# A change to a kernel

A Trainium2 kernel in raw Bass. Each change is traced through the code before it is run; then its result is given, and at the end why.

## The inputs

From the reference program:

~~~python
kernel_name = 'mk_conv_attn_hybrid_d4_conv_nhwc128_r2_65a61b'
~~~

The reference program's inputs, by name, type and shape:

~~~text
x: float32 [2, 32, 32, 64]
L0_conv_w_in: float32 [256, 64]
L0_conv_conv_w: float32 [128, 1, 3, 3]
L0_conv_conv_b: float32 [128]
L0_conv_x_proj_w: float32 [4, 40, 128]
L0_conv_dt_w: float32 [4, 128, 8]
L0_conv_dt_b: float32 [4, 128]
L0_conv_A_logs: float32 [512, 16]
L0_conv_Ds: float32 [512]
L0_conv_ln_w: float32 [128]
L0_conv_ln_b: float32 [128]
L0_conv_w_out: float32 [64, 128]
L1_conv_Wf: float32 [64, 64]
L1_conv_bf: float32 [64]
L1_conv_Wi: float32 [64, 64]
L1_conv_bi: float32 [64]
L1_conv_Wd: float32 [64, 64]
L1_conv_bd: float32 [64]
L1_conv_A_real: float32 [32, 7, 7]
L1_conv_A_imag: float32 [32, 7, 7]
L1_conv_B_real: float32 [32, 7, 7]
L1_conv_B_imag: float32 [32, 7, 7]
L2_attn_w_in: float32 [384, 64]
L2_attn_w_out: float32 [64, 128]
L2_attn_b_out: float32 [64]
L2_attn_ln_w: float32 [64]
L2_ffn_router_w: float32 [64, 8]
L2_ffn_router_b: float32 [8]
L2_ffn_expert_w: float32 [8, 64, 64]
L2_ffn_expert_b: float32 [8, 64]
L3_attn_v_matrix: float32 [4, 8, 1, 64, 64]
L3_attn_q_matrix: float32 [4, 8, 1, 64, 64]
L3_ffn_sigma: float32 [16]
L3_ffn_phi: float32 [2048, 16]
L3_ffn_M_u: float32 [4, 3, 64, 64]
L3_ffn_M_phi_plus: float32 [4, 16, 64, 64]
L3_ffn_M_phi_minus: float32 [4, 16, 64, 64]
L3_ffn_log_weights: float32 [4]
L3_ffn_gumbel: float32 [4]
~~~

## The kernel

This version passes the check below. Parts that the changes do not touch are left out, as marked.

~~~python
from contextlib import ExitStack
import numpy as np
import concourse.bass as bass
from concourse import mybir
F32 = mybir.dt.float32
F32R = mybir.dt.float32r
ALU = mybir.AluOpType
ACT = mybir.ActivationFunctionType
AX = mybir.AxisListType
ADD, SUB, MUL, MAX, MIN = ALU.add, ALU.subtract, ALU.mult, ALU.max, ALU.min
P = 128
B, H, W, C = 2, 32, 32, 64
L = H * W
HALF = L // 2
DI, NS, RANK = 128, 16, 8
DIRS = (1, 2, 3, 0)
ND = len(DIRS)
BLOCKS = ND * B
UNITS = BLOCKS * NS
PAIRS = UNITS // 2
C2 = C // 2
KK = 49
HEADS, DH = 4, 32
TILES = 8
UN = TILES * B
E = 8
LAYERS, LH = 4, 8
KF = 16
TAPS = 3
TOE = 2 * HALF + 1
SPANS = ((0, 64), (64, 128), (128, 256), (256, 512))
LOG_RATE_MAX, STEP_MIN = 69.0, 1e-28
_o = 0
CONST = {}
# ... lines 35 to 38 left out
NCONST = _o
NFIRST = CONST["low"][1]
V_CONVB, V_D, V_LNW, V_LNB, V_BF, V_BI, V_BD, V_BOUT, NVEC = 0, 1, 5, 6, 7, 9, 11, 13, 14
R_LNW, R_RB, R_LW, R_GU, NROW = 0, 64, 72, 76, 80
STEPS = {
# ... lines 44 to 51 left out
def wait(engine, sem, value):
    if isinstance(value, int) and value <= 0:
        return
    engine.wait_ge(sem, value)
def program(nc, x_cm, consts, vec, rows, w_in, conv_w, w_dt, w_bc, par, w_out, w_gate, ab, dft,
            w_qv, w_k, w_attn, w_router, w_expert, b_expert, v_t, q_t, phi, sigma, m_phi, m_u, out):
    with ExitStack() as ctx:
        def sb(name, shape, dtype=F32):
            return ctx.enter_context(nc.sbuf_tensor(name, shape, dtype))
        sems = {}
        def sig(name):
            if name not in sems:
                sems[name] = ctx.enter_context(nc.semaphore(name))
            return sems[name]
        steps_made = {engine: 0 for engine in STEPS}
        def step_of(name):
            return next((engine, names.index(name) + 1) for engine, names in STEPS.items() if name in names)
        def reach(name):
            engine, value = step_of(name)
            steps_made[engine] += 1
            assert steps_made[engine] == value, name
            return sig(engine + "_steps")
        def after(name):
            engine, value = step_of(name)
            return sig(engine + "_steps"), value
        ps = ctx.enter_context(nc.psum_tensor("ps", [P, 8, HALF], F32))
        def banks(a, n=2):
            return ps[:, a:a + n, :].rearrange("p a n -> p (a n)")
# ... lines 80 to 86 left out
        def con(name):
            return cst[:, CONST[name][0]:CONST[name][1]]
        ident = con("ident")
        sel = sb("sel", [P, NS, P], F32R)
        PAD, FRONT, STACKED = 34 * 34, 22 * DI, 2 * HALF
# ... lines 92 to 94 left out
        AREA = 36 * L - 640
        DECAYS, STATES, PRODS, COPIES = 3, 4, 3, 3
        LAG = 2
        area = sb("area", [P, AREA])
        cut = [0]
        def take(n):
            a = cut[0]
            cut[0] += n
            assert cut[0] <= AREA, cut
            return area[:, a:a + n]
# ... lines 105 to 127 left out
        def c_raw(n):
            return rows_raw if n else y_first[:, 0:HALF]
# ... lines 130 to 156 left out
        cut[0] = KF * TOE + 4 * L
        v_sb = take(LAYERS * 256).rearrange("p (l n) -> p l n", l=LAYERS)
        q_sb = take(LAYERS * 4 * P).rearrange("p (l h m) -> p l h m", l=LAYERS, h=4)
        gates = take(6 * P)
        g_two = take(2 * P).rearrange("p (b m) -> p b m", b=B)
        scaled = area[:, cut[0] - L:cut[0]].rearrange("p (i m) -> p i m", i=8)
        t_sb = ln_q[:, 0:512]
        g_sb, is_sb, u_sb, wt_sb = (ln_q[:, 512 + P * a:512 + P * (a + 1)] for a in range(4))
        cut[0] = later
        w_work = take(2 * 256).rearrange("p (a n) -> p a n", a=2)
# ... lines 167 to 190 left out
        phi_dram = nc.dram_tensor("phi_scaled", [2 * KF, 640], F32)
        c_dram = nc.dram_tensor("c_rows", [BLOCKS, 2, NS, L], F32)
        def chainer(engine, sem):
            count = [0]
            def link(ins, hold=True):
                count[0] += 1
                ins.then_inc(sem, 1)
                if hold:
                    engine.wait_ge(sem, count[0])
            return link
        def block_of(u):
            n, i = divmod(u, NS)
            b, k = image_and_way(n)
            return n, b, k, i
        def image_and_way(n):
            b, at = divmod(n, ND)
            return b, (at + 3 * (b == 0)) % ND
        def half(ap, h):
            return ap[:, h * HALF:(h + 1) * HALF]
        def c_landed(engine, u):
            engine.wait_ge(sig(f"c_in_{u % COPIES}"), 16 * (u // COPIES + 1))
        def scan_order(t, k):
            if k == 3:
                return t
            if k == 1:
                return t[:, ::-1]
            turned = t.rearrange("p (h w) -> p w h", h=H)
            return turned if k == 0 else turned[:, ::-1, ::-1]
        def part(view, k, h):
            return half(view, h) if k % 2 else view[:, 16 * h:16 * h + 16, :]
        def lines(t, k):
            return t if k % 2 else t.rearrange("p (w h) -> p w h", w=W)
        EXTRA = {1: ("spec", 0), 2: ("spec", 1), 3: ("skip", 0), 5: ("var", 0)}
        JOB_BEFORE = {2: ("gate", 0)}
# ... lines 225 to 231 left out
        AIDED = [NS * _n + _i for _n in range(1, BLOCKS)
                 for _i in ((2, 6, 11) if _n < ND else (6, 11) if _n < BLOCKS - 1 else (6, 12))]
        LATE = [NS * _n + _i for _n in range(BLOCKS)
                for _i in ((2, 6, 8, 9, 10, 12) if _n == 0 else (2, 3, 4, 7, 8, 9, 12, 15) if _n < BLOCKS - 1 else (4, 15))]
        SKIP_AT = (8, UNITS // 2 + NS)
# ... lines 237 to 241 left out
        BANK = {turn: 2 * (at % 3) for at, turn in enumerate(slots)}
        BANK["z", 0], BANK["rows", 0], BANK["gate", 1] = 4, 2, 6
        FREED = {"z": "relu_ready", "b": "scanned", "a": "scanned", "soft": "delta_ready", "rows": "rows_rounded", "gate": "z_ready", "spec": "spec_out",
                 "skip": "skip_copied", "var": "var_logged", "proj": "proj_copied"}
        SERVED = {u - 3: turn for u, turn in JOB_BEFORE.items() if u > 2}
        OUT_AT, VAR_AT = BANK["b", UNITS - 3], BANK["b", UNITS - 2]
        def own_drives(u):
            return u - sum(v < u for v in AIDED)
        def drive_pair(u):
            return banks(BANK["b", u])
        def halves(t):
            return t[:, 0:HALF], t[:, HALF:L]
# ... lines 254 to 265 left out
            def pairs(t):
                return t.rearrange("p (r n) -> p r n", r=2)
            f, i, x, v, m, n, lg = (pairs(t) for t in (sp_f, sp_i, sp_x, sp_v, sp_m, sp_n, sp_a))
            def both(t):
                return t.unsqueeze(1).broadcast_to([P, 2, HALF])
            def tt(out, a, b, op, hold=True):
                link(dve.tensor_tensor(out, a, b, op), hold)
            def stt(out, a, scalar, b, op0, op1, hold=True):
                link(dve.scalar_tensor_tensor(out, a, scalar, b, op0, op1), hold)
# ... lines 275 to 330 left out
        def units(t):
            return t.rearrange("p (u c) -> p u c", u=UN)
        def over(t, n):
            return t.unsqueeze(2).broadcast_to([P, t.shape[1], n])
        tok_flat = tok[:].rearrange("p j n -> p (j n)")
        st_sum, st_var, st_rstd, st_dif = (small[:, a:a + UN] for a in (64, 80, 96, 112))
        bn = small[:, 256:352].rearrange("p (u s) -> p u s", u=UN)
        def norm_dve(dve, link, n, src, dst, by_half=None):
            for u in range(UN):
                if by_half and u % (UN // 2) == 0:
                    dve.wait_ge(sig(by_half), 1 + 2 * u // UN)
                ins = dve.bn_stats(bn[:, u, :], units(src)[:, u, :])
            link(ins)
            dve.tensor_tensor(st_sum, bn[:, :, 1], bn[:, :, 4], ADD)
            link(dve.tensor_tensor(st_dif, bn[:, :, 1], bn[:, :, 4], SUB), False)
            link(dve.tensor_tensor(st_var, bn[:, :, 2], bn[:, :, 5], ADD))
            link(dve.tensor_tensor(st_dif, st_dif, st_dif, MUL))
            dve.scalar_tensor_tensor(st_var, st_dif, C / 4, st_var, MUL, ADD).then_inc(sig("norm_var"), 1)
            link(dve.scalar_tensor_tensor(units(ln_c), over(st_sum, C), -0.5, units(src), MUL, ADD))
            dve.wait_ge(sig("norm_rstd"), n)
            for h in range(2):
                own = slice(h * UN // 2, (h + 1) * UN // 2)
                dve.tensor_tensor(units(dst)[:, own, :], units(ln_c)[:, own, :], over(st_rstd[:, own], C),
                                  MUL).then_inc(sig("normed"), 1)
        def norm_act(act, link, n):
            act.wait_ge(sig("norm_var"), n)
            link(act.activation(st_rstd, st_var, ACT.Ln, bias=eps5[:], scale=1.0 / C))
            act.activation(st_rstd, st_rstd, ACT.Exp, scale=-0.5).then_inc(sig("norm_rstd"), 1)
        def filtered(engine, p, g):
            s, t = divmod(g, 2)
            wait(engine, sig("convolved"), 4 * p + g + 1)
            if g == 0:
                wait(engine, sig("mixed"), 2 * p)
            b = 0 if engine is nc.scalar else 1
            dst = filt[64 * s:64 * s + 64, :, b, t * HALF:(t + 1) * HALF].rearrange("p a (y n) -> p y a n", y=2)
            src = ps[64 * b:64 * b + 64, 2 + 2 * (g % 2):4 + 2 * (g % 2), :].rearrange("p y (a n) -> p y a n", a=2)
            if b == 0:
                engine.activation(dst, src, ACT.Copy).then_inc(sig("filtered_0"), 1)
            else:
                engine.tensor_copy(dst, src).then_inc(sig("filtered_1"), 1)
        def filter_loop(engine, split_rows):
            def pair(p, parity, more):
                for g in range(4):
                    filtered(engine, p, g)
                    if more and g < 2:
                        split_rows(2 * p + 2 + g, 1 - parity, g)
            pair(0, 0, True)
            with engine.Fori(0, KF // 4 - 1) as twice:
                pair(2 * twice + 1, 1, True)
                pair(2 * twice + 2, 0, True)
            pair(KF // 2 - 1, 1, False)
        def copy_g(engine, l, copy, src):
            b = 0 if engine is nc.vector else 1
            engine.wait_ge(sig("g_done"), l + 1)
            own = slice(64 * b, 64 * b + 64)
            extra = () if b == 0 else (ACT.Copy,)
            for row in range(2):
                at = slice(64 * row, 64 * row + 64)
                copy(g_two[at, b, at], src[own, own], *extra)
            copy(g_sb[own, own], src[own, own], *extra).then_inc(sig(f"g_ready_{b}"), 1)
        def back(engine):
            engine.wait_ge(sig("mixed"), KF)
            h = 0 if engine is nc.scalar else 1
            dst = y_back[:, h * HALF:(h + 1) * HALF].rearrange("p (g n) -> p g n", n=P)[:, :, ::-1]
            src = ps[:, h, :].rearrange("p (g n) -> p g n", n=P)
            if h == 0:
                engine.activation(dst, src, ACT.Copy).then_inc(sig("back_0"), 1)
            else:
                engine.tensor_copy(dst, src).then_inc(sig("back_1"), 1)
        block = ctx.enter_context(nc.Block())
        @block.sync
        def _(sp):
            def load(name, dst, src):
                sp.dma_start(dst, src).then_inc(sig(name), 16)
            load("x_in", x_res[:], x_cm)
            load("w_in_in", w_in_sb, w_in)
            load("pair_in", cst[:, 0:NFIRST], consts[:, 0:NFIRST])
            load("conv_w_in", convw_b, conv_w.broadcast_to([P, 9 * DI]))
            load("w_dt_in", w_dt_sb, w_dt)
            load("vecs_in", vecs[:], vec)
            load("w_rows_in", w_rows, w_bc)
            load("par_in", par_sb[:], par)
            load("consts_in", cst[:, NFIRST:], consts[:, NFIRST:])
            load("rows_in", rowb[:], rows.broadcast_to([P, NROW]))
            load("filters_in", phi_sb, phi)
            load("filters_in", sig_sb[:, 0:1], sigma)
            load("out_gate_in", w_out_sb[:], w_out)
            load("out_gate_in", w_gate_sb[:], w_gate)
            load("out_gate_in", ab_sb, ab)
            load("out_gate_in", dft_sb[0:2 * KK, :, :], dft)
            sp.wait_ge(*after("phi_scaled"))
            sp.dma_start(phi_dram.ap(), phi_sb).then_inc(sig("phi_out"), 16)
            def c_rows_out(n):
                sp.wait_ge(sig("rows_rounded"), n + 1)
                src = c_raw(n)
                for what in ((0, 1) if n else (1,)):
                    for h in range(2):
                        at = 64 * what + 32 * h
                        sp.dma_start(c_dram.ap()[n, what, :, h * HALF:(h + 1) * HALF],
                                     src[at:at + NS, :]).then_inc(sig("c_rows_out"), 16)
            def b_row_in(v):
                at = AIDED.index(v)
                if at:
                    sp.wait_ge(sig("scanned"), AIDED[at - 1] + 1)
                n, i = divmod(v, NS)
                sp.wait_ge(sig("c_rows_out"), 32 + 64 * n)
                sp.dma_start(aid, c_dram.ap()[n, 0, i:i + 1, :].broadcast_to([P, L])).then_inc(sig("b_in"), 16)
# ... lines 438 to 450 left out
            for i in range(4):
                load("m_in", m_in[i], m_phi[:, i])
            load("linear_weights_in", v_sb, v_t)
            load("linear_weights_in", q_sb, q_t)
            sp.wait_ge(sig("joined"), 3)
# ... lines 456 to 465 left out
            for odd, cols in ((0, HALF), (1, HALF + 1)):
                src = bass.AP(phi_dram, 640 * odd + 1 - odd, [[1, P], [2 * 640, KF], [1, cols]])
                sp.dma_start(toep[:, :, odd * HALF:odd * HALF + cols], src).then_inc(sig("toep_in"), 16)
            for h in range(2):
                sp.wait_ge(sig("out_ready"), h + 1)
# ... lines 471 to 473 left out
        def _(pool):
# ... lines 475 to 491 left out
            def weigh(u):
                pool.wait_ge(sig("scanned"), u + 1)
                c_landed(pool, u)
                wait(pool, sig("summed"), u - PRODS + 1)
                k = block_of(u)[2]
                pool.tensor_tensor(scan_order(prod[:, u % PRODS, :], k), lines(state[:, u % STATES, :], k),
                                   lines(c_sb[:, u % COPIES, :], k), MUL).then_inc(sig("weighed"), 1)
            def soft_sum(n):
                b, k = image_and_way(n)
                pool.wait_ge(sig("delta_ready"), n + 1)
                wait(pool, sig("driven"), own_drives(NS * (n - 1)))
                pool.tensor_tensor(lines(u_in[:, n % 2, :], k), lines(delta[:, n % 2, :], k),
                                   scan_order(xc[:, b, :], k), MUL).then_inc(sig("u_ready"), 1)
            def aid_drive(v):
                n, at = v // NS, AIDED.index(v)
                pool.wait_ge(sig("u_ready"), n + 1)
                pool.wait_ge(sig("b_in"), 16 * (at + 1))
                pool.tensor_tensor(aid, aid, u_in[:, n % 2, :], MUL).then_inc(sig("pool_driven"), 1)
            def split_rows(n):
                pool.wait_ge(sig("rows_masked"), n)
                wait(pool, sig("b_spread"), own_drives(NS * (n - 1)))
                pool.tensor_tensor(b_rows[:, n % 2, :], rows_raw[0:64], rows_mask[0:64], ADD).then_inc(sig("rows_ready"), 1)
            def pair_sum(t, made):
                pool.wait_ge(sig("spec_act"), made)
                pool.tensor_tensor(t[:, 0:HALF], t[:, 0:HALF], t[:, HALF:L], ADD).then_inc(sig("spec_pool"), 1)
            def signed(dst, r):
                pool.tensor_scalar(dst[:, 0, :], spec[:, r, :], -1.0, None, MUL)
                pool.tensor_copy(dst[:, 1, :], spec[:, r, :]).then_inc(sig("signed"), 1)
            for u in range(UNITS - 1):
# ... lines 521 to 533 left out
                elif (n, i) == (3, 12):
                    pool.wait_ge(sig("spec_act"), 3)
                    for r in range(2):
                        ins = pool.tensor_tensor(spec[:, r, :], half(scales, 0), spec[:, r, :], MUL)
                    ins.then_inc(sig("spec_pool"), 1)
                elif (n, i) == (3, 14):
                    pool.wait_ge(sig("skip_copied"), 1)
# ... lines 541 to 577 left out
            def weights(k, a):
                if not isinstance(k, int) or k >= 2:
                    pool.wait_ge(sig("mixed"), k - 1)
                pool.tensor_copy(w_work[:, a:a + 1, :], w_seg[:, bass.ds(k, 1), :]).then_inc(sig("w_work_set"), 1)
# ... lines 582 to 588 left out
        def _(act):
# ... lines 590 to 597 left out
            def x_high(b):
                own = slice(64 * b, 64 * b + 64)
                act.activation(pads[b][own, 1:33, 1:33], x_norm[own].rearrange("p (h w) -> p h w", h=H),
                               ACT.Copy).then_inc(sig("x_high"), 1)
            x_high(0)
# ... lines 603 to 632 left out
            def rows_round(n):
                act.wait_ge(sig("rows_done"), n + 1)
                wait(act, sig("rows_ready"), n)
                if n == 0:
                    act.wait_ge(sig("rows_ready"), 1)
                    act.activation(c_raw(0)[64:128], ps[64:128, BANK["rows", 0], :], ACT.Copy).then_inc(sig("rows_rounded"), 1)
                    return
                wait(act, sig("c_rows_out"), 64 * n - 32)
                src = ps[:, BANK["rows", n], :]
                act.activation(rows_raw, src, ACT.Copy)
                act.activation(high(rows_high[0:64]), src[0:64], ACT.Copy).then_inc(sig("rows_rounded"), 1)
            def rows_masked(n):
                act.wait_ge(sig("rows_rounded"), n + 1)
                act.activation(rows_mask[0:64], rows_high[0:64], ACT.Copy, scale=con("low")[0:64]).then_inc(sig("rows_masked"), 1)
# ... lines 647 to 659 left out
            def conv_out(b):
                for h in range(2 - b):
                    act.wait_ge(sig("conv_done"), 1 + h + 2 * b)
                    own = slice(h * HALF, (h + 1) * HALF) if b == 0 else slice(0, L)
                    act.activation(xc[:, b, own], banks((0, 6)[b])[:, own], ACT.Silu,
                                   bias=vecs[:, V_CONVB:V_CONVB + 1]).then_inc(sig("xc_ready"), 1)
            act.wait_ge(sig("par_neg"), 1)
# ... lines 667 to 679 left out
            def gate_out(b):
                act.wait_ge(sig("gate_done"), b + 1)
                act.activation(z_gate[:, b, :], banks(BANK["gate", b]), ACT.Silu).then_inc(sig("z_ready"), 1)
# ... lines 683 to 709 left out
            def weigh_ident():
                act.wait_ge(*after("picked"))
                for i in range(8):
                    ins = act.activation(scaled[:, i, :], ident, ACT.Copy, scale=small[:, 56 + i:57 + i])
                ins.then_inc(sig("scaled_set"), 1)
            def first_image(step):
                if step == 0:
# ... lines 717 to 789 left out
            for h in range(2):
                act.wait_ge(sig("y_var"), h + 1)
                own = half(rstd, h)[64:128]
                link(act.activation(own, ps[64:128, VAR_AT + h, :], ACT.Ln, bias=eps5[64:128]))
                act.activation(own, own, ACT.Exp, scale=-0.5).then_inc(sig("y_rstd"), 1)
            act.wait_ge(sig("gn_var"), 2)
            link(act.activation(small[:, 4:5], small[:, 3:4], ACT.Ln, bias=eps5[:]))
            act.activation(small[:, 5:6], small[:, 4:5], ACT.Exp, scale=-0.5).then_inc(sig("gn_rstd"), 1)
            def pairs(t):
                return t.rearrange("p (r n) -> p r n", r=2)
            act.preload_act_table_set("sigmoid_and_others")
            for g, (dst, col) in enumerate(((sp_f, None), (sp_i, V_BI))):
                act.wait_ge(sig("gates_done"), 2 + g)
                for r in range(2):
                    bias = small[:, 26 + r:27 + r] if col is None else vecs[:, col + r:col + r + 1]
                    ins = act.activation(pairs(dst)[:, r, :], ps[:, 2 * g + r, :], ACT.Sigmoid, bias=bias)
                ins.then_inc(sig("gates_out"), 1)
            act.preload_act_table_set("natural_log_exp_and_others")
            act.wait_ge(sig("gates_done"), 4)
            for r in range(2):
                bias = vecs[:, V_BD + r:V_BD + r + 1]
                ins = act.activation(pairs(sp_a)[:, r, :], ps[:, 4 + r, :], ACT.Abs, bias=bias)
            ins.then_inc(sig("gates_out"), 1)
            act.wait_ge(sig("trace_set"), 1)
            act.activation(sp_o, sp_d, ACT.Square).then_inc(sig("trace_sq"), 1)
# ... lines 815 to 817 left out
            def span_out(i):
                act.wait_ge(sig("m_summed"), i + 1)
                act.activation(w_seg.rearrange("p k (g e) -> p k g e", g=4)[:, :, 3 - i, :],
                               banks(6).rearrange("p (k e) -> p k e", k=KF), ACT.Copy).then_inc(sig("m_added"), 1)
# ... lines 822 to 834 left out
            def to_tokens(n, dst, first=2):
                for h in range(2):
                    act.wait_ge(sig("turned"), 2 * n - 1 + h)
                    act.activation(dst[:, h * HALF:(h + 1) * HALF], ps[:, first + h, :],
                                   ACT.Copy).then_inc(sig("turned_out"), 1)
            to_tokens(1, tok_flat)
            norm_act(act, link, 1)
            span_out(3)
            to_tokens(2, xn_t, 0)
            act.wait_ge(*after("k_max"))
            act.activation(k_e, ps[:, 4:8, :].rearrange("p a n -> p (a n)"), ACT.Exp, bias=small[:, 129:130],
                           accum_out=small[:, 130:131]).then_inc(reach("k_exp"), 1)
            def value(h):
                act.wait_ge(sig("qv_done"), 2 * h + 4)
                act.activation(v_tok[:, h * L:(h + 1) * L], banks(2), ACT.Copy).then_inc(sig("v_out"), 1)
            def query(h):
                act.wait_ge(sig("q_shifted"), h + 1)
                act.activation(q_e[:, h * L:(h + 1) * L], q_e[:, h * L:(h + 1) * L], ACT.Exp).then_inc(sig("q_exp"), 1)
            query(0)
            value(0)
            act.wait_ge(*after("k_turned"))
            act.activation(k_tok, ps[:, 4:8, :].rearrange("p a n -> p (a n)"), ACT.Copy).then_inc(reach("k_tok_ready"), 1)
            value(1)
            query(1)
            for h in range(2):
                act.wait_ge(sig("q_turned"), h + 1)
                act.activation(q_t_sb[:, h * L:(h + 1) * L], banks(2 * h), ACT.Copy).then_inc(sig("q_t_ready"), 1)
            for h in range(2):
                act.wait_ge(sig("attended"), h + 1)
                act.activation(xn[:, h * HALF:(h + 1) * HALF], ps[:, 6 + h, :], ACT.Identity,
                               bias=vecs[:, V_BOUT:V_BOUT + 1]).then_inc(sig("attended_out"), 1)
            norm_act(act, link, 2)
            norm_act(act, link, 3)
            to_tokens(3, xn_t, 0)
            act.wait_ge(*after("r_shifted"))
            act.activation(gates[:, 0:P], gates[:, 0:P], ACT.Exp).then_inc(reach("r_exp"), 1)
            act.wait_ge(*after("g_turned"))
            act.activation(gates[:, 5 * P:6 * P], ps[:, 3, 0:P], ACT.Copy).then_inc(reach("g_t_ready"), 1)
            norm_act(act, link, 4)
            to_tokens(4, xn_t, 0)
            act.wait_ge(*after("zeroed"))
            copy_g(act, 0, act.activation, ps[:, 2, 0:P])
            for l in range(LAYERS):
                act.wait_ge(sig("t_done"), l + 1)
                act.activation(t_sb, ps[:, 3, :], ACT.Copy).then_inc(sig("t_out"), 1)
                act.wait_ge(sig("wt_done"), l + 1)
                act.activation(wt_sb, ps[:, 6, 0:P], ACT.Copy).then_inc(sig("wt_out"), 1)
                if l == 0:
                    act.wait_ge(sig("ar_in"), 16)
                    for i in range(4):
                        act.activation(ar_in[:, i, :], ar_in[:, i, :], ACT.Copy,
                                       scale=small[:, 56 + i:57 + i]).then_inc(sig("ar_weighted"), 1)
                if l < LAYERS - 1:
                    copy_g(act, l + 1, act.activation, ps[:, 7, 0:P])
            act.wait_ge(*after("w_turned"))
            act.activation(wt_sb, ps[:, 6, 0:P], ACT.Copy).then_inc(reach("w_out_ready"), 1)
            def toep_high(k, parity, a):
                if not isinstance(k, int) or k >= 4:
                    act.wait_ge(sig("convolved"), 2 * (k - a) - 4)
                act.activation(toep_hl[parity][:, a, 0:1, :], toep[:, bass.ds(k, 1), :],
                               ACT.Copy).then_inc(sig("toep_high"), 1)
            act.wait_ge(sig("toep_in"), 32)
            for a in range(2):
                toep_high(a, 0, a)
            norm_act(act, link, 5)
            for h in range(2):
                act.wait_ge(sig("normed"), 9 + h)
                act.activation(half(xn_hl[:, 0, :], h), half(xn, h), ACT.Copy).then_inc(sig("xn_high"), 1)
            act.wait_ge(sig("turned"), 10)
            for t in range(2):
                act.activation(u_t[:, t, 1:HALF + 1].rearrange("p (q n) -> p q n", q=4),
                               banks(0).rearrange("p (q t n) -> p t q n", q=4, t=2)[:, t, :, ::-1],
                               ACT.Copy).then_inc(sig("u_t_ready"), 1)
            filter_loop(act, toep_high)
            back(act)
        @block.vector
        def _(dve):
            link = chainer(dve, sig("dve_step"))
            pair_ps = ps[:, 7, 0:2]
            def group_norm(x, n):
                for h in range(2):
                    link(dve.bn_stats(small[:, 8 + 6 * h:14 + 6 * h], x[:, h * HALF:(h + 1) * HALF]))
                dve.bn_aggr(small[:, 0:2], small[:, 8:20]).then_inc(sig("gn_stats"), 1)
                dve.wait_ge(sig("gn_pair"), n)
                link(dve.tensor_copy(small[:, 20:22], pair_ps))
                link(dve.tensor_tensor(small[:, 2:3], small[:, 0:1], small[:, 20:21], SUB))
                dve.scalar_tensor_tensor(small[:, 3:4], small[:, 2:3], small[:, 2:3], small[:, 21:22],
                                         MUL, ADD).then_inc(sig("gn_var"), 1)
                dve.wait_ge(sig("gn_rstd"), n)
# ... lines 924 to 927 left out
            def x_low(b):
                own, other = slice(64 * b, 64 * b + 64), slice(64 * (1 - b), 64 * (1 - b) + 64)
                dve.wait_ge(sig("x_high"), b + 1)
                dve.tensor_tensor(pads[b][other, 1:33, 1:33], x_norm[own].rearrange("p (h w) -> p h w", h=H),
                                  pads[b][own, 1:33, 1:33].bitcast(F32), SUB).then_inc(sig("x_low"), 1)
            x_low(0)
            dve.wait_ge(sig("front_high"), 1)
# ... lines 935 to 965 left out
            def drive_unit(u):
                n, b, k, i = block_of(u)
                if i == 0:
                    dve.wait_ge(sig("u_ready"), n + 1)
                dve.wait_ge(sig("b_spread"), own_drives(u) + 1)
                dve.tensor_tensor(drive_pair(u), drive_pair(u), u_in[:, n % 2, :], MUL).then_inc(sig("driven"), 1)
            def scan_unit(u):
                dve.wait_ge(sig("decayed"), u + 1)
                wait(dve, sig("weighed"), u - STATES + 1)
                if u in AIDED:
                    dve.wait_ge(sig("pool_driven"), AIDED.index(u) + 1)
                    dve.tensor_tensor_scan(state[:, u % STATES, :], banks(BANK["a", u]), aid, 0.0,
                                           MUL, ADD).then_inc(sig("scanned"), 1)
                else:
                    dve.wait_ge(sig("driven"), own_drives(u) + 1)
                    dve.tensor_tensor_scan(state[:, u % STATES, :], decay[:, u % DECAYS, :], drive_pair(u), 0.0,
                                           MUL, ADD).then_inc(sig("scanned"), 1)
# ... lines 983 to 1019 left out
            for h in range(2):
                dve.wait_ge(sig("y_rstd"), h + 1)
                dve.wait_ge(sig("l0_half"), h + 1)
                own = half(scaled_out, h)[64:128]
                link(dve.tensor_tensor(own, ps[64:128, OUT_AT + h, :], half(rstd, h)[64:128], MUL))
                link(dve.tensor_tensor(half(x_res[:], h)[64:128], half(x_res[:], h)[64:128], own, ADD))
            group_norm(x_res, 2)
            dve.tensor_scalar(xn1, x_res[:], small[:, 20:21], small[:, 5:6], SUB, MUL).then_inc(sig("gn_out"), 1)
# ... lines 1028 to 1033 left out
            for h in range(2):
                dve.wait_ge(sig("x_summed"), 3 + h)
                own = slice(2 * h, 2 * h + 2)
                dve.tensor_tensor(quarters(xn_t)[:, own, ::-1, :], quarters(x_res[:])[:, own], quarters(banks(0))[:, own],
                                  ADD).then_inc(sig("joined"), 1)
            norm_dve(dve, link, 1, tok_flat, xn, "turned_out")
            for h in range(2):
                dve.wait_ge(sig("qv_done"), h + 1)
                for b in range(B):
                    col = 132 + 2 * h + b
                    ins = dve.tensor_reduce(small[:, col:col + 1], ps[:, 4 + 2 * b + h, :], AX.X, MAX)
            link(ins)
            link(dve.tensor_reduce(small[:, 128:129], small[:, 132:136], AX.X, MAX))
            dve.tensor_scalar(small[:, 129:130], small[:, 128:129], -1.0, None, MUL).then_inc(reach("k_max"), 1)
            q_banks = banks(0).rearrange("p (u h d) -> p u h d", u=8, h=HEADS)
            def q_half(h):
                st = small[:, 136 + 32 * h:168 + 32 * h]
                rep = st.rearrange("p (u h) -> p u h", u=8).unsqueeze(3).broadcast_to([P, 8, HEADS, DH])
                return st, rep, q_e[:, h * L:(h + 1) * L].rearrange("p (u h d) -> p u h d", u=8, h=HEADS)
            def q_shift(h):
                st, rep, q = q_half(h)
                dve.wait_ge(sig("qv_done"), 2 * h + 3)
                link(dve.tensor_reduce(st.rearrange("p (u h) -> p u h", u=8), q_banks, AX.X, MAX))
                dve.tensor_tensor(q, q_banks, rep, SUB).then_inc(sig("q_shifted"), 1)
            def q_share(h):
                st, rep, q = q_half(h)
                dve.wait_ge(sig("q_exp"), h + 1)
                link(dve.tensor_reduce(st.rearrange("p (u h) -> p u h", u=8), q, AX.X, ADD))
                link(dve.reciprocal(st, st))
                dve.tensor_tensor(q, q, rep, MUL).then_inc(sig("q_ready"), 1)
# ... lines 1064 to 1074 left out
            def row(col, n=C):
                return rowb[:, col:col + n].unsqueeze(1).broadcast_to([P, UN, n])
# ... lines 1077 to 1090 left out
            dve.wait_ge(*after("r_exp"))
            def first_best(dst, src, best):
                link(dve.tensor_reduce(best, src, AX.X, MAX))
                link(dve.tensor_tensor(dst, src, over(best, E), ALU.is_equal))
                link(dve.tensor_tensor(dst, dst, ranks, MUL))
                link(dve.tensor_reduce(den, dst, AX.X, MAX))
                link(dve.tensor_tensor(dst, dst, over(den, E), ALU.is_equal))
            first_best(g2, lg, top)
            link(dve.scalar_tensor_tensor(lg, g2, -2.0, lg, MUL, ADD))
            first_best(g3, lg, top2)
            link(dve.tensor_tensor(g3, g3, over(top2, E), MUL))
            link(dve.tensor_tensor(g2, g2, g3, ADD))
            link(dve.tensor_scalar(den, top2, 1.0, None, ADD))
            link(dve.reciprocal(den, den))
            dve.tensor_tensor(g2, g2, over(den, E), MUL).then_inc(reach("gates_ready"), 1)
            dve.wait_ge(*after("gates_ready"))
            for u in range(UN):
                dve.wait_ge(sig("expert_done"), u + 1)
                if u >= 4 and u % 2:
                    dve.wait_ge(sig("odd_sum"), (u - 4) // 2 + 1)
                elif u >= 4:
                    dve.wait_ge(sig("even_sum"), (u - 4) // 2 + 1)
                dve.tensor_tensor(prods[u % 4].rearrange("p (e c) -> p e c", e=E),
                                  ps[:, 4 + u % 4, :].rearrange("p (e c) -> p e c", e=E),
                                  g2[:, u, :].unsqueeze(2).broadcast_to([P, E, C]), MUL).then_inc(sig("weighted"), 1)
                if u % 2 == 1:
                    dve.wait_ge(sig("weighted"), u)
                    dve.tensor_reduce(units(xn)[:, u - 1, :], prods[(u - 1) % 4].rearrange("p (e c) -> p c e", e=E),
                                      AX.X, ADD).then_inc(sig("even_sum"), 1)
            dve.wait_ge(sig("even_sum"), UN // 2)
            dve.wait_ge(sig("odd_sum"), UN // 2)
            dve.wait_ge(*after("bias_done"))
            link(dve.tensor_tensor(tok_flat, banks(0), xn, ADD))
            dve.sem_inc(reach("moe_done"), 1)
            norm_dve(dve, link, 4, tok_flat, xn)
            dve.memset(is_sb, 0.0)
            dve.memset(g_sb, 0.0)
            dve.memset(g_two, 0.0).then_inc(reach("zeroed"), 1)
            dve.wait_ge(*after("zeroed"))
            copy_g(dve, 0, dve.tensor_copy, ps[:, 2, 0:P])
            for l in range(LAYERS):
                dve.wait_ge(sig("s_done"), l + 1)
                wait(dve, sig("wt_done"), l)
                for b in range(B):
                    r = slice(64 * b, 64 * b + 64)
                    ins = dve.scalar_tensor_tensor(is_sb[r, r], ps[r, 4, r], 1.0 / (L * LH), con("ident")[r, r],
                                                   MUL, ADD)
                ins.then_inc(sig("is_ready"), 1)
                if l < LAYERS - 1:
                    dve.wait_ge(sig("gs_done"), l + 1)
                    dve.tensor_copy(u_sb, ps[:, 5, 0:P]).then_inc(sig("gs_out"), 1)
                    copy_g(dve, l + 1, dve.tensor_copy, ps[:, 7, 0:P])
            def toep_low(k, parity, a):
                dve.wait_ge(sig("toep_high"), k + 1)
                rows = toep_hl[parity]
                dve.tensor_tensor(rows[:, a, 1:2, :], toep[:, bass.ds(k, 1), :],
                                  rows[:, a, 0:1, :].bitcast(F32), SUB).then_inc(sig("toep_low"), 1)
            for a in range(2):
                toep_low(a, 0, a)
            dve.wait_ge(*after("lin_out"))
            link(dve.tensor_tensor(tok_flat, tok_flat, banks(0), ADD))
            dve.sem_inc(reach("lin_done"), 1)
            norm_dve(dve, link, 5, tok_flat, xn)
            for h in range(2):
                dve.wait_ge(sig("xn_high"), h + 1)
                dve.tensor_tensor(half(xn_hl[:, 1, :], h), half(xn, h), half(xn_hl[:, 0, :], h).bitcast(F32),
                                  SUB).then_inc(sig("xn_low"), 1)
            filter_loop(dve, toep_low)
            back(dve)
            for h in range(2):
                dve.wait_ge(sig("out_turned"), h + 1)
                dve.tensor_tensor(fin[:, h * HALF:(h + 1) * HALF], tok_flat[:, h * HALF:(h + 1) * HALF],
                                  ps[:, 2 + h, :], ADD).then_inc(sig("out_ready"), 1)
        @block.tensor
        def _(pe):
            def pair_mean(n):
                pe.wait_ge(sig("gn_stats"), n)
                pe.matmul(ps[:, 7, 0:2], con("pair"), small[:, 0:2], start=True, stop=True).then_inc(sig("gn_pair"), 1)
            def keep_busy(bank, times, cols=HALF):
                for _ in range(times):
                    pe.matmul(ps[:, bank, 0:cols], ident, cst[:, 0:cols], start=True, stop=True)
# ... lines 1172 to 1179 left out
            def convolution(b, h):
                for t in range(9):
                    dy, dx = divmod(t, 3)
                    for part in range(2):
                        mm = pe.matmul(ps[:, (0, 6)[b] + h, :], front_hl[:, part, t * DI:(t + 1) * DI],
                                       pads[b][:, 16 * h + dy:16 * h + dy + 16, dx:dx + W],
                                       start=(t + part == 0), stop=(t + part == 9))
                if h == 1 or b == 0:
                    mm.then_inc(sig("conv_done"), 1)
            def gate(b):
                if b == 0:
                    pe.wait_ge(sig("relu_ready"), 1)
                else:
                    pe.wait_ge(sig("xc_ready"), 3)
                for h in range(2):
                    for low in range(2):
                        mm = pe.matmul(ps[:, BANK["gate", b] + h, :], front_hl[:, low, 10 * DI:11 * DI],
                                       pads[b][:, 16 * h + 1:16 * h + 17, 1:1 + W], start=(low == 0), stop=(low == 1))
                mm.then_inc(sig("gate_done"), 1)
            def project_z(n):
                b, k = image_and_way(n)
                for h in range(2):
                    pe.wait_ge(sig("xc_ready"), 1 + h if n == 0 else 2 + b)
                    mm = pe.matmul(ps[:, BANK["z", n] + h, :], w_z[:, k, :], half(xc[:, b, :], h), start=True, stop=True)
                mm.then_inc(sig("z_done"), 1)
            def project_rows(n):
                b, k = image_and_way(n)
                for what in range(2):
                    for h in range(2):
                        at = 32 * (2 * what + h)
                        mm = pe.matmul(ps[at:at + 32, BANK["rows", n], :], w_rows[:, k, what, :],
                                       part(scan_order(xc[:, b, :], k), k, h), start=True, stop=True)
                mm.then_inc(sig("rows_done"), 1)
            def slot_free(at):
                kind, i = slots[at - 3]
                pe.wait_ge(sig(FREED[kind]), i + 1)
            def spread_b(u):
                n, b, k, i = block_of(u)
                if i == 0:
                    pe.wait_ge(sig("rows_ready"), n + 1)
                for h in range(2):
                    at = 32 * h
                    mm = pe.matmul(ps[:, BANK["b", u] + h, :], sel[at:at + 32, i, :], b_rows[at:at + 32, n % 2, :],
                                   start=True, stop=True)
                mm.then_inc(sig("b_spread"), 1)
            def soft_terms(n, h):
                pe.wait_ge(sig("log_ready"), n + 1)
                pe.wait_ge(sig("rest_ready"), n + 1)
                for at, term in enumerate((tz, te, tw, ta)):
                    mm = pe.matmul(ps[:, BANK["soft", n] + h, :], ident, half(term, h), start=(at == 0), stop=(at == 3))
                if h == 1:
                    mm.then_inc(sig("soft_done"), 1)
# ... lines 1232 to 1346 left out
            def add_parts(bank):
                for h in range(2):
                    pe.matmul(ps[:, bank + h, :], ident, half(sp_m, h), start=True, stop=False)
                    mm = pe.matmul(ps[:, bank + h, :], ident, half(sp_n, h), start=False, stop=True)
                mm.then_inc(sig("x_summed"), 1)
            def segment(i):
                wait(pe, sig("m_added"), i)
                for h in range(2):
                    for s in range(2):
                        mm = pe.matmul(ps[:, 6 + h, :], scaled[:, 4 * s + i, :], half(m_in[i][:, s], h),
                                       start=(i + s == 0), stop=(i + s == 4), skip_group_check=True)
                mm.then_inc(sig("m_summed"), 1)
            def merged(src, r, last):
                for h in range(2):
                    mm = pe.matmul(ps[:, h, :], merge[:, h, r, :], src[:, r * HALF:(r + 1) * HALF],
                                   start=not (r or last), stop=(r == 1))
                    if r == 1:
                        mm.then_inc(sig("x_summed"), 1)
# ... lines 1365 to 1381 left out
            merged(sp_v, 1, True)
            def turn(src, bank, made=0, what="normed"):
                for j in range(TILES):
                    if j % 4 == 0:
                        wait(pe, sig(what), made and made - 1 + j // 4)
                    mm = pe.transpose(ps[:, bank + j // 4, (j % 4) * P:(j % 4 + 1) * P], src(j), ident)
                    if j % 4 == 3:
                        mm.then_inc(sig("turned"), 1)
            def tile(t):
                return lambda j: t[:, j * P:(j + 1) * P]
# ... lines 1392 to 1402 left out
            def queries_and_values(h):
                for what in range(2):
                    wait(pe, sig(("q_shifted", "v_out")[what]), h)
                    for j in range(4 * h, 4 * h + 4):
                        mm = pe.matmul(ps[:, 2 * what + j % 4 // 2, j % 2 * 256:(j % 2 + 1) * 256], tile(xn_t)(j),
                                       w_qv_sb[:, what * 256:(what + 1) * 256], start=True, stop=True)
                    mm.then_inc(sig("qv_done"), 1)
# ... lines 1410 to 1437 left out
                mm.then_inc(sig("attended"), 1)
            for h in range(2):
                pe.wait_ge(sig("attended_out"), h + 1)
                for j in range(4):
                    mm = pe.transpose(ps[:, 4 + h, j * P:(j + 1) * P], tile(xn)(4 * h + j), ident)
            mm.then_inc(reach("attn_out"), 1)
            keep_busy(0, 14)
            turn(tile(xn), 0, 6)
            for j in range(TILES):
                if j % 4 == 0:
                    pe.wait_ge(sig("turned_out"), 5 + j // 4)
                mm = pe.matmul(ps[:, 2, j * 16:(j + 1) * 16], tile(xn_t)(j), w_rt_sb, start=True, stop=True)
            mm.then_inc(reach("router_done"), 1)
            for u in range(UN):
                if u == 4:
                    pe.wait_ge(*after("gates_ready"))
                    pe.transpose(ps[:, 3, 0:P], gates[:, P:2 * P], ident).then_inc(reach("g_turned"), 1)
                if u >= 4:
                    pe.wait_ge(sig("weighted"), u - 3)
                pe.matmul(ps[:, 4 + u % 4, :], tile(xn_t)(u // B), w_exp_sb[:, (u % B) * 512:(u % B + 1) * 512],
                          start=True, stop=True).then_inc(sig("expert_done"), 1)
            pe.wait_ge(*after("g_t_ready"))
            for h in range(2):
                pe.matmul(ps[:, h, :], gates[:, 5 * P:6 * P], half(b_exp_sb, h), start=True, stop=False)
                mm = pe.matmul(ps[:, h, :], ident, half(tok_flat, h), start=False, stop=True)
            mm.then_inc(reach("bias_done"), 1)
            keep_busy(3, 8)
            for j in range(TILES):
                if j % 4 == 0:
                    pe.wait_ge(sig("normed"), 7 + j // 4)
                mm = pe.matmul(ps[:, 2, 0:P], tile(xn)(j), tile(xn)(j), start=(j == 0), stop=(j == TILES - 1))
            mm.then_inc(sig("g_done"), 1)
            turn(tile(xn), 0)
            pe.wait_ge(sig("linear_weights_in"), 32)
            for l in range(LAYERS):
                for b in range(B):
                    pe.wait_ge(sig(f"g_ready_{b}"), l + 1)
                    mm = pe.matmul(ps[:, 3, b * 256:(b + 1) * 256], g_two[:, b, :], v_sb[:, l, :],
                                   start=True, stop=True)
                mm.then_inc(sig("t_done"), 1)
                keep_busy(0, 1, 256)
                pe.wait_ge(sig("t_out"), l + 1)
                t_pairs = t_sb.rearrange("p (b h e) -> p b h e", b=B, h=4)
                for h in range(4):
                    mm = pe.matmul(ps[:, 4, 0:P].rearrange("p (b e) -> p b e", b=B), q_sb[:, l, h, :],
                                   t_pairs[:, :, h, :], start=(h == 0), stop=(h == 3))
                mm.then_inc(sig("s_done"), 1)
                keep_busy(0, 1, 256)
                pe.wait_ge(sig("is_ready"), l + 1)
                if l < LAYERS - 1:
                    pe.matmul(ps[:, 5, 0:P], g_sb, is_sb, start=True, stop=True).then_inc(sig("gs_done"), 1)
                wait(pe, sig("wt_out"), l)
                pe.matmul(ps[:, 6, 0:P], is_sb, wt_sb if l else ident, start=True, stop=True).then_inc(sig("wt_done"), 1)
                if l < LAYERS - 1:
                    pe.wait_ge(sig("gs_out"), l + 1)
                    pe.matmul(ps[:, 7, 0:P], is_sb, u_sb, start=True, stop=True).then_inc(sig("g_done"), 1)
                    keep_busy(0, 1, 256)
            pe.wait_ge(sig("wt_out"), LAYERS)
            pe.transpose(ps[:, 6, 0:P], wt_sb, ident).then_inc(reach("w_turned"), 1)
            pe.wait_ge(*after("w_out_ready"))
            pe.wait_ge(sig("turned_out"), 8)
            for j in range(TILES):
                mm = pe.matmul(ps[:, j // 4, (j % 4) * P:(j % 4 + 1) * P], tile(xn_t)(j), wt_sb, start=True, stop=True)
            mm.then_inc(reach("lin_out"), 1)
            keep_busy(6, 7)
            turn(tile(xn), 0, 10)
            pe.wait_ge(sig("xn_low"), 2)
            def convolve(p, parity, g):
                s, t = divmod(g, 2)
                if g == 0:
                    pe.wait_ge(sig("toep_low"), 2 * p + 2)
                for b in range(B):
                    wait(pe, sig(f"filtered_{b}"), 4 * p + g - 1)
                first = 0 if s == 0 else HALF + t
                for q in range(4):
                    j = 2 * q + (t ^ s)
                    for i, (x_part, row_part) in enumerate(((0, 0), (0, 1), (1, 0))):
                        for y in range(q // 2, 2):
                            at = max(q, 2 * y)
# ... lines 1517 to 1538 left out
            def pair(p, parity):
                for g in range(4):
                    convolve(p, parity, g)
                    if g == 0:
                        for a in range(2):
                            mix(2 * p - 2 + a, a, isinstance(p, int) and p == 1 and a == 0)
# ... lines 1545 to 1557 left out
            for g in (3, 2, 1, 0):
                lo, hi = SPANS[g]
                bank, at = lo // 256, lo % 256
                out_v = ps[:, bank, :].rearrange("p (t n) -> p t n", t=2)[:, :, at:at + hi - lo]
                for a, dst, src in ((0, out_v, u_t[:, :, 1 + lo:1 + hi]), (2, out_v, u_t[:, :, lo:hi]),
                                    (1, out_v[:, 0, :], u_t[:, 1, lo:hi]), (1, out_v[:, 1, :], u_t[:, 0, 1 + lo:1 + hi])):
                    pe.matmul(dst, w_ar[:, g, a, :], src, start=False, stop=False,
                              skip_group_check=True)
            mix(KF - 2, 0)
# ... lines 1567 to 1578 left out
    def part(name):
        return c[:, CONST[name][0]:CONST[name][1]]
# ... lines 1581 to 1597 left out
    at = (12 + k[:, None] // 7) * (t[None, :] // W) + (12 + k[:, None] % 7) * (t[None, :] % W)
# ... lines 1599 to 1601 left out
def layouts(i):
    two = lambda a: np.concatenate([a, a], 0)
    d = list(DIRS)
    def blocks(a):
        out = np.zeros((B, C) + a.shape[1:-1] + (B, a.shape[-1]), np.float32)
        for b in range(B):
            out[b, ..., b, :] = a
        return out.reshape((P,) + a.shape[1:-1] + (B * a.shape[-1],))
    def heads(a):
        return a.reshape(LAYERS, 4, 2, C, C).transpose(2, 4, 0, 1, 3).reshape(P, LAYERS, 4, C)
# ... lines 1612 to 1618 left out
    for col, name in ((V_BF, "bf"), (V_BI, "bi"), (V_BD, "bd")):
        vec[:, col:col + 2] = np.tile(i["L1_conv_" + name].reshape(2, C2).T, (4, 1))
    vec[:, V_BOUT] = np.tile(i["L2_attn_b_out"], 2)
# ... lines 1622 to 1661 left out
_OUT = ((P, TILES * P), "float32")
def kernel(**inputs):
    import concourse.bacc as _bacc
    from concourse.bass_utils import run_bass_kernel_spmd as _run
    arrays = {f"in_{k}_dram": np.ascontiguousarray(v) for k, v in
              layouts({k: np.asarray(v) for k, v in inputs.items()}).items()}
    nc = _bacc.Bacc("TRN2", target_bir_lowering=False, num_devices=1)
    args = [nc.dram_tensor(k, a.shape, mybir.dt.from_np(a.dtype), kind="ExternalInput").ap()
            for k, a in arrays.items()]
    out = nc.dram_tensor("out_0_dram", _OUT[0], F32, kind="ExternalOutput").ap()
    program(nc, *args, out)
    got = _run(nc, [arrays], core_ids=[0]).results[0]["out_0_dram"]
    return got[::-1].reshape(P, 4, 2, B, C).transpose(3, 1, 0, 2, 4).reshape(B, H, W, C)
~~~

## The check

Each version is built for the chip and then run in the instruction-level simulator with its race detector on. The run must end, and the outputs must be finite and agree with the reference within bounds. A version can fail by a data race, a semaphore race, a deadlock, NaN or inf, wrong values, a read of memory that it has not written, or a refusal by the build. The simulator fills memory that was never written with NaN and refuses most reads of bytes that still belong to an earlier tile. The race detector takes semaphore waits and drains, with what follows from them, as order. Queue order serves between TensorE's matmuls and transposes, except in the row-tile case below; on another engine it does not order a compute instruction's write after an earlier compute instruction's read, whatever the distance. It also counts as data races, when nothing orders them, two engines on one PSUM bank and 32-partition quadrant, reads included; two matmuls from different row tiles of one tiling mode into one bank and quadrant; and two Pool instructions in which different Q7 cores both read or both write the same 16 partitions, the cores being counted from each operand's start partition. A wait on an engine's compute instruction covers its earlier compute instructions. Most reads of SBUF or PSUM bytes last written under another tensor's name are refused, padding included.

## Change 1, to the kernel above

~~~diff
--- before.py
+++ after.py
@@ -386,8 +386,9 @@
             extra = () if b == 0 else (ACT.Copy,)
             for row in range(2):
                 at = slice(64 * row, 64 * row + 64)
-                copy(g_two[at, b, at], src[own, own], *extra)
-            copy(g_sb[own, own], src[own, own], *extra).then_inc(sig(f"g_ready_{b}"), 1)
+                ins = copy(g_two[at, b, at], src[own, own], *extra)
+            ins.then_inc(sig(f"g_ready_{b}"), 1)
+            copy(g_sb[own, own], src[own, own], *extra)
         def back(engine):
             engine.wait_ge(sig("mixed"), KF)
             h = 0 if engine is nc.scalar else 1
@@ -876,7 +877,7 @@
             copy_g(act, 0, act.activation, ps[:, 2, 0:P])
             for l in range(LAYERS):
                 act.wait_ge(sig("t_done"), l + 1)
-                act.activation(t_sb, ps[:, 3, :], ACT.Copy).then_inc(sig("t_out"), 1)
+                act.activation(t_sb[:, 256:512], ps[:, 1, 0:256], ACT.Copy).then_inc(sig("t_out"), 1)
                 act.wait_ge(sig("wt_done"), l + 1)
                 act.activation(wt_sb, ps[:, 6, 0:P], ACT.Copy).then_inc(sig("wt_out"), 1)
                 if l == 0:
@@ -1129,6 +1130,8 @@
             dve.wait_ge(*after("zeroed"))
             copy_g(dve, 0, dve.tensor_copy, ps[:, 2, 0:P])
             for l in range(LAYERS):
+                dve.wait_ge(sig("t_done"), l + 1)
+                dve.tensor_copy(t_sb[:, 0:256], ps[:, 3, 0:256]).then_inc(sig("t_out"), 1)
                 dve.wait_ge(sig("s_done"), l + 1)
                 wait(dve, sig("wt_done"), l)
                 for b in range(B):
@@ -1472,11 +1475,11 @@
             for l in range(LAYERS):
                 for b in range(B):
                     pe.wait_ge(sig(f"g_ready_{b}"), l + 1)
-                    mm = pe.matmul(ps[:, 3, b * 256:(b + 1) * 256], g_two[:, b, :], v_sb[:, l, :],
+                    mm = pe.matmul(ps[:, 3 - 2 * b, 0:256], g_two[:, b, :], v_sb[:, l, :],
                                    start=True, stop=True)
                 mm.then_inc(sig("t_done"), 1)
                 keep_busy(0, 1, 256)
-                pe.wait_ge(sig("t_out"), l + 1)
+                pe.wait_ge(sig("t_out"), 2 * l + 2)
                 t_pairs = t_sb.rearrange("p (b h e) -> p b h e", b=B, h=4)
                 for h in range(4):
                     mm = pe.matmul(ps[:, 4, 0:P].rearrange("p (b e) -> p b e", b=B), q_sb[:, l, h, :],
~~~

### Trace

1. The diff, hunk by hunk.
 - `copy_g`: `g_ready_{b}` moves from the `g_sb` copy to the second `g_two` copy; the `g_sb` copy now comes last and increments nothing.
 - ACT layer loop: the `t_sb` copy shrinks to columns 256:512, sourced from `ps[:, 1, 0:256]`; `t_out` +1 stays.
 - DVE layer loop: a new wait on `t_done` ≥ l+1 and a new copy of `ps[:, 3, 0:256]` into `t_sb[:, 0:256]`, with `t_out` +1.
 - PE layer loop: the b=1 product goes to `ps[:, 1, 0:256]` (3 − 2·1 = 1), b=0 stays in bank 3; the wait on `t_out` becomes 2l+2.

2. Values and layout. `t_pairs = t_sb.rearrange("p (b h e) -> p b h e", b=B, h=4)` puts b=0 in columns 0:256 and b=1 in 256:512. DVE fills the first from bank 3 (b=0) and ACT the second from bank 1 (b=1). Each product is 256 fp32 columns, within the 512 of a bank, with `start=True`. The arithmetic is unchanged. DVE already writes PSUM data into the `ln_q` slices by `dve.tensor_copy(u_sb, ps[:, 5, 0:P])`, so the new copy has the same kind of operands and is legal.

3. Does PE read `g_sb` before it is complete, now that `g_ready_b` fires early? The reader is `pe.matmul(ps[:, 5, 0:P], g_sb, is_sb, ...)`, after `pe.wait_ge(sig("is_ready"), l + 1)` and, earlier, the `t_out` wait.
 - DVE half: `copy_g(dve, l, ...)` issues the `g_sb` copy before the `t_sb` copy and before the `is_sb` writes of trip l. A wait on an engine's compute instruction covers its earlier compute instructions, so `is_ready` ≥ l+1 covers it.
 - ACT half: ACT's `g_sb` copy of layer l precedes its `t_out` increment of layer l. This half stands or falls with whether the wait for 2l+2 really includes ACT's increment, so the count needs care.

4. The count on `t_out`. Trip 0: ACT adds one and DVE adds one, each after `t_done` ≥ 1; PE waits for 2. Could DVE add a second before ACT adds its first? DVE's second needs `t_done` ≥ 2, which PE posts in trip 1, after its trip 0 wait for 2. The same gate holds ACT back. So 2 means exactly one from each. Trip 1: base 2, wait 4, third increments gated by `t_done` 3. Trip 3: base 6, wait 8, and no more follow. The two increments arrive in either order, but the wait needs both, so only one set of increments can meet it; `linear_weights_in` has the same form, two loads awaited as 32. The only printed waiter on `t_out` is PE. ACT's half of `g_sb` is therefore covered as well.

5. Is bank 1 free when PE first writes it? Just before the loop, `turn(tile(xn), 0)` writes banks 0 and 1, and ACT evacuates them in `to_tokens(4, xn_t, 0)`, whose second copy reads `ps[:, 1, :]`. ACT then runs `copy_g(act, 0, ...)`, whose second `g_two` copy raises `g_ready_1` to 1. PE executes `pe.wait_ge(sig(f"g_ready_{b}"), l + 1)` with b=1 before the bank 1 matmul. The moved increment still comes after `to_tokens(4)` on ACT, so that read is finished. DVE's older read of `banks(0)` is the `moe_done` addition, which precedes `norm_dve(dve, link, 4, ...)` and hence `normed` 7 and 8, which PE awaited. Bank 1 is clear of both readers.

6. Banks 1 and 3 from trip to trip. During ACT's read of bank 1, PE runs `keep_busy(0, 1, 256)` in bank 0 and then stops at `t_out`. DVE reads bank 3, ACT bank 1: different banks. Next writes come in trip l+1, after PE passed 2l+2 in trip l, by which both reads had completed. After trip 3, the `lin_out` matmuls write banks 0 and 1 following the 8 on `t_out`. No overlap remains.

7. The trailing `g_sb` copies read PSUM after `g_ready`. For layer 0 the source is `ps[:, 2, 0:P]`; within the loop PE writes banks 3, 1, 0, 4, 5, 6 and 7, not 2. For later layers the source is bank 7. The next bank 7 write is at the end of trip l, behind that trip's `t_out` wait, which covers the trailing copies of both engines. DVE reads partitions 0:64 and ACT 64:128, different quadrants, so the two engines do not collide with each other. Following the chip's rule in the Trainium skill's PSUM page, that collisions go by bank and quadrant, this is clean.

8. Overwriting `g_sb`. Layer l+1's copy waits `g_done` ≥ l+2, posted by PE's bank 7 matmul, which is issued after the `gs` matmul that reads `g_sb`; TensorE matmuls complete in order. At trip 2, `copy_g(…, 3, …)` writes `g_sb` that trip 3 never reads. For layer 0 both engines wait for `zeroed`, carried by the last of three memsets, so the off-diagonal zeros are in place. `g_two` is protected by the same `g_done` wait.

9. Overwriting `t_sb` from a new engine. DVE's write in trip l+1 waits `t_done` ≥ l+2, issued by PE after the four bank 4 matmuls of trip l that read `t_sb`. For trip 0, `t_sb = ln_q[:, 0:512]` may hold earlier data whose uses lie partly in omitted lines. The wait on `t_done` ≥ 1 follows `g_ready_0` and `g_ready_1`, so it covers everything earlier on DVE and ACT up to those copies, and PE's earlier reads. That is the cover ACT's original whole-width write had, besides DVE's own wait on `odd_sum`. The trailing `g_sb` copies touch `ln_q` columns from 512 up, disjoint from `t_sb`.

10. Can the new DVE wait close a cycle? Trip 0: PE needs `g_ready_0`, `g_ready_1` ≥ 1, both issued before the loops; it posts `t_done` 1; ACT and DVE post `t_out`; PE posts `s_done` 1; DVE posts `is_ready`; PE posts `gs_done` and `wt_done`; DVE posts `gs_out`, ACT `wt_out`; PE posts `g_done` 2; both run `copy_g` 1. DVE then waits `t_done` 2, which needs only those two `g_ready` increments. Trip 3 skips `copy_g`, and PE ends at `wt_out` 4. ACT's `ar_in` wait in trip 0 comes after its `t_out` and is unchanged. The chain advances every trip.

11. Weighing. The riskiest new access is PE's read of ACT's half of `g_sb`, no longer under `g_ready_1`; `pe.wait_ge(sig("t_out"), 2 * l + 2)` closes it, since ACT's counted copy follows its `g_sb` copy. The new use of bank 1 is closed by `g_ready_1` after `to_tokens(4)`. The forecast is that the version will pass; the residue lies in omitted lines that could touch `t_out` or `ln_q`.

Verdict before the run: it passes the check (chance of passing: 93 in 100).

### Result

The version passed the check. It also gave the right result on a Trainium2 chip.

## Why change 1 passed

A near version failed with a data race:

~~~text
PsumBankConflict: PSUM bank conflict (core 0): Activation READ(ps) and the earlier DVE READ(ps) both use PSUM bank 3, partitions 0-31, and nothing orders them: the earlier instruction is DVE instruction #502 and engine Activation is only synchronized with DVE instructions through #500.
Prior Instruction I-3189 : DVE TensorCopy wait:S[t_done]>=1 out=[dt.float32@area_set+29712:[[36224, 128], [1, 256]]] in=[dt.float32@ps_set+1536:[[4096, 128], [1, 256]]]  update:S[t_out]++1
[cut]
~~~

From that version to this one:

~~~diff
--- before.py
+++ after.py
@@ -878,5 +878,5 @@
             for l in range(LAYERS):
                 act.wait_ge(sig("t_done"), l + 1)
-                act.activation(t_sb[:, 256:512], ps[:, 3, 256:512], ACT.Copy).then_inc(sig("t_out"), 1)
+                act.activation(t_sb[:, 256:512], ps[:, 1, 0:256], ACT.Copy).then_inc(sig("t_out"), 1)
                 act.wait_ge(sig("wt_done"), l + 1)
                 act.activation(wt_sb, ps[:, 6, 0:P], ACT.Copy).then_inc(sig("wt_out"), 1)
@@ -1476,5 +1476,5 @@
                 for b in range(B):
                     pe.wait_ge(sig(f"g_ready_{b}"), l + 1)
-                    mm = pe.matmul(ps[:, 3, b * 256:(b + 1) * 256], g_two[:, b, :], v_sb[:, l, :],
+                    mm = pe.matmul(ps[:, 3 - 2 * b, 0:256], g_two[:, b, :], v_sb[:, l, :],
                                    start=True, stop=True)
                 mm.then_inc(sig("t_done"), 1)
~~~

The easiest place to break was the split evacuation. `t_sb` is now filled by two engines, both released by the same `t_done` ≥ l+1, and nothing orders the DVE copy against the ACT copy.

The near version kept both products in bank 3: DVE read columns 0:256 and ACT read `ps[:, 3, 256:512]`. Its message names that pair: ACT's read against the DVE copy whose input is at `ps_set+1536`, which is 3 × 512, so bank 3. Disjoint columns do not help. By the check's text, the message and the Trainium skill's PSUM page, two engines conflict on a bank and quadrant, reads included.

In this version `ps[:, 3 - 2 * b, 0:256]` puts b=1 in bank 1, and ACT reads `ps[:, 1, 0:256]`, so the unordered reads use different banks. The earlier kernel had one ACT copy of `ps[:, 3, :]` and no second reader.

Bank 1 is free in time: ACT raises `g_ready_1` only after `to_tokens(4, xn_t, 0)`. In later trips `pe.wait_ge(sig("t_out"), 2 * l + 2)` needs both copies. That wait also covers ACT's late `g_sb` copy, which precedes its `t_out` increment; DVE's own late copy is likewise ahead of its `t_out`.

The trace in hindsight. The forecast was right. Step 6 decided it: "DVE reads bank 3, ACT bank 1: different banks" is exactly the difference the near version lacks, though the step gives it one clause and step 11 ranks the `g_sb` read as riskier. Steps 3 to 5 support it: the waits of 2, 4 and 8 on `t_out` recount correctly, each met by one increment per engine per trip. Step 9 rested partly on left-out lines for earlier uses of `ln_q`, and step 11 kept a doubt about left-out lines touching `t_out` or `ln_q`; the passing run reports no fault there. The right result on a Trainium2 chip was stated separately.

To carry over. When one engine's PSUM evacuation is split between two engines released by the same semaphore, check that their source banks differ, or that they read different 32-partition quadrants; disjoint columns of one bank still conflict, even for two reads.
